# A change to a kernel

A Trainium2 kernel in raw Bass. Each change is traced through the code before it is run; then its result is given, and at the end why.

## The inputs

The reference program's inputs, by name, type and shape:

~~~text
x: float32 [6250, 128]
src: int32 [106250]
dst: int32 [106250]
edge_attr_64: float32 [106250, 64]
L0_gnn_W1: float32 [3, 128, 256]
L0_gnn_b1: float32 [3, 256]
L0_gnn_gamma: float32 [3, 256]
L0_gnn_beta: float32 [3, 256]
L0_gnn_W2: float32 [3, 256, 128]
L0_gnn_b2: float32 [3, 128]
L1_gnn_nw0: float32 [64, 128]
L1_gnn_ew0: float32 [64, 64]
L1_gnn_fnw0: float32 [128, 128]
L1_gnn_fnb0: float32 [128]
L1_gnn_few0: float32 [128, 128]
L1_gnn_feb0: float32 [128]
L1_gnn_g0: float32 [128]
L1_gnn_b0: float32 [128]
L1_gnn_nw1: float32 [64, 128]
L1_gnn_ew1: float32 [64, 128]
L1_gnn_fnw1: float32 [128, 128]
L1_gnn_fnb1: float32 [128]
L1_gnn_few1: float32 [128, 128]
L1_gnn_feb1: float32 [128]
L1_gnn_g1: float32 [128]
L1_gnn_b1: float32 [128]
L1_gnn_nw2: float32 [64, 128]
L1_gnn_ew2: float32 [64, 128]
L1_gnn_fnw2: float32 [128, 128]
L1_gnn_fnb2: float32 [128]
L1_gnn_few2: float32 [128, 128]
L1_gnn_feb2: float32 [128]
L1_gnn_g2: float32 [128]
L1_gnn_b2: float32 [128]
~~~

## The kernel

This version passes the check below. Parts that the changes do not touch are left out, as marked.

~~~python
from contextlib import ExitStack
import concourse.bass as bass
from concourse import mybir
F32, I32, BF16 = mybir.dt.float32, mybir.dt.int32, mybir.dt.bfloat16
ALU = mybir.AluOpType
ACT = mybir.ActivationFunctionType
AX = mybir.AxisListType.X
N, E, D, DE, HID, HALF = 6250, 106250, 128, 64, 256, 64
ROW = D + HALF
L = 3
P = 128
TILE = 125
SPLIT = TILE // 16 * 16
CH = 250
NCH = N // CH
J = 4
GE = P * J
NG = -(-E // GE)
LAST = E - (NG - 1) * GE
W = P // 3
WW = 2 * W
NP = N + WW
GT = NG // 2
RING = 8
NPAIR, SLOTS = NG // 2, RING // 2
# ... lines 26 to 34 left out
class At:
    def __init__(self, base, off):
        self.base, self.off = base, off
    def __sub__(self, lag):
        return At(self.base, self.off - lag)
    def inside(self, n):
        return self.base is not None or 0 <= self.off < n
    def times(self, m, c=0):
        return self.off * m + c if self.base is None else self.base * m + (self.off * m + c)
def pipeline(e, n, unroll, peel, tail, body):
    end = peel + (n - peel - 1) // unroll * unroll
    for i in range(peel):
        body(At(None, i))
    with e.Fori(peel, end, unroll) as base:
        base = e.bass.s_assert_within(base, peel, end - unroll,
                                      skip_runtime_bounds_check_because="the loop counts by its step")
        for u in range(unroll):
            body(At(base, u))
    for i in range(end, n + tail):
        body(At(None, i))
def wait(e, sem, i, m=1, c=None):
    v = i.times(m, m if c is None else c)
    if not isinstance(v, int) or v > 0:
        e.wait_ge(sem, v)
def gnn_kernel(nc, a, out):
    with ExitStack() as ctx:
# ... lines 61 to 66 left out
        x_mid = dram("x_mid", [N, D])
# ... lines 68 to 75 left out
        hid = acc
        x_rows = acc[0:TILE, :, :].rearrange("p k n -> p (k n)")[:, 0:2 * NCH * D].rearrange("p (t d) -> p t d", d=D)
        mid_rows = xT_all[0:TILE, :].rearrange("p (t d) -> p t d", d=D)
# ... lines 79 to 82 left out
        Z0 = sb("Z0", [P, NP])
# ... lines 84 to 87 left out
        onehot = sb("onehot", [P, RING, J, P])
        spare = sb("spare", [P, 4, GE])
# ... lines 90 to 92 left out
        work = sb("work", [P, 6, GE])
# ... lines 94 to 98 left out
        slot = ring[:, :, :, :].rearrange("p s j c -> p s (j c)")
# ... lines 100 to 104 left out
        ident = sb("ident", [P, P])
# ... lines 106 to 117 left out
        cmax = sb("cmax", [P, NCH])
# ... lines 119 to 124 left out
        b1, gam, bet, b2 = params[:, 0:2], params[:, 2:4], params[:, 4:6], params[:, 6:7]
        W1 = params[:, 7:7 + HID]
        W2 = params[:, 7 + HID:7 + 2 * HID].rearrange("p (h m) -> p h m", h=2)
        vecs = sb("vecs", [P, 4 * L])
        ps = [ctx.enter_context(nc.psum_tensor(f"ps{i}", [P, 512], F32)) for i in range(8)]
        def cols(i):
            return bass.ds(i.times(CH), CH) if not isinstance(i.times(CH), int) else slice(i.off * CH, (i.off + 1) * CH)
        def rows_of(t, i):
            v = t.rearrange("(c p k) d -> c p k d", p=TILE, k=2)
            return v[i.off, :, :, :] if i.base is None else v[bass.ds(i.times(1), 1), :, :, :].rearrange("o p k d -> (o p) k d")
        def by_node(v):
# ... lines 136 to 142 left out
        def stores(e, S, names, n):
            for b, name in enumerate(names):
                e.wait_ge(S(name), 32 * len(range(b, n, len(names))))
        def by_sixteens(e, to, of, done, rows=TILE):
            split = rows // 16 * 16
            e.dma_start(to[0:split], of[0:split]).then_inc(done, 16)
            e.dma_start(to[split:rows], of[split:rows]).then_inc(done, 16)
        def begin(e, S):
            e.sem_inc(S("issued"), 1)
        phases = []
        general_phases = []
        TABLE = ["table0", "table1", "table2", "table3"]
# ... lines 155 to 225 left out
        def shift_pe(e, S):
            e.wait_ge(S("max_col"), 1)
            e.transpose(ps[2][0:1, 0:P], small[:, 11:12], ident[:, :]).then_inc(S("max_row"), 1)
            e.wait_ge(S("max_one"), 1)
            e.matmul(ps[3][:, 0:1], ones[:, :], small[0:1, 12:13], start=True, stop=True).then_inc(S("max_all"), 1)
        def shift_dve(e, S):
            e.tensor_reduce(small[:, 11:12], cmax[:, :], AX, ALU.max).then_inc(S("max_col"), 1)
            shift_rest(e, S)
# ... lines 234 to 241 left out
        SHIFT = "max_col max_row max_one max_all shift".split()
        def row_stats(e, S, rows, i, t=None):
            if i.base is None:
                q = i.off if t is None else 2 * i.off + t
                return e.bn_stats(rstat[:, q, :], rows[:, q, :])
            q = bass.ds(i.times(1) if t is None else i.times(2, t), 1)
            return e.bn_stats(rstat[:, q, :].rearrange("p o s -> p (o s)"), rows[:, q, :].rearrange("p o d -> p (o d)"))
        def row_scales(e, S):
# ... lines 250 to 255 left out
            mean, var, diff = (mv[0:TILE, k, :] for k in range(3))
# ... lines 257 to 264 left out
            e.sem_inc(S("var"), 1)
# ... lines 266 to 269 left out
            e.sem_inc(S("norm"), 1)
# ... lines 271 to 285 left out
        def setup_phase():
            TILES = 2 * NCH
            PART = TILES // 5
            STEP = 4
            STEPS = -(-TILES // STEP)
            hrow = [work[0:TILE, b, 0:STEP * D].rearrange("p (k d) -> p k d", k=STEP) for b in range(4)]
# ... lines 292 to 316 left out
            def dve(e, S):
                for k in range(5):
                    at = slice(k * PART, (k + 1) * PART)
# ... lines 320 to 339 left out
            def act(e, S):
                for k in range(5):
                    at = slice(k * PART, (k + 1) * PART)
                    by_sixteens(e, x_rows[:, at, :], a["x"][:, k * PART * D:(k + 1) * PART * D].rearrange("p (t d) -> p t d", d=D), S(f"x{k}"))
                row_roots(e, S)
                for i in range(STEPS):
# ... lines 346 to 348 left out
                    for k, t in enumerate(tiles(i)):
                        ins = e.activation(hrow[i % 4][:, k, :], x_rows[:, t, :], ACT.Relu, bias=sh[0:TILE, t:t + 1],
                                           scale=sc[0:TILE, t:t + 1])
# ... lines 352 to 406 left out
        def general_part(general):
            return {who: (lambda e, S, who=who: general(who, e, S)) for who in ("sync", "pool", "act", "pe", "dve")}
# ... lines 409 to 435 left out
        def turn_rows(bank, rows, width=P):
# ... lines 437 to 510 left out
        def edge_layers_general():
# ... lines 512 to 546 left out
            def sums(e, S, g):
# ... lines 548 to 550 left out
                def add(c, d):
# ... lines 552 to 564 left out
        ALL = "baton all_dst0 all_dst1 all_dst2 all_ea all_term all_cols".split()
# ... lines 566 to 582 left out
        def make_onehot(e, i, onehot):
            g = bass.ds(i.times(1), 1)
            to = rel[:, g, :].rearrange("p o j -> p (o j)").rearrange("p (j o) -> p j o", o=1).broadcast_to([P, J, W])
            at = iota_w[:, 0:W].rearrange("p (o w) -> p o w", o=1).broadcast_to([P, J, W])
# ... lines 587 to 589 left out
        def edges_phase(layer):
# ... lines 591 to 600 left out
            at = SLOTS * 2 * J * WW
            sums = [flat[:, at + b * 4 * WW:at + (b + 1) * 4 * WW].rearrange("p (k w) -> p k w", k=2) for b in range(SLOTS)]
            by_node = [work[0:WW, 4 + b, 0:wide] for b in range(2)]
# ... lines 604 to 654 left out
            def act(e, S):
# ... lines 656 to 660 left out
                def step(i):
                    if i.inside(NPAIR):
                        b = i.off % SLOTS
                        parts = halves(i)
# ... lines 665 to 673 left out
                    if term and (i - 2).inside(NPAIR):
                        k = i - 2
                        for g in range(2):
# ... lines 677 to 679 left out
                            e.activation(term_out[k.off % 2][:, g, :], ps[4 + g][:, :], ACT.Copy).then_inc(S("term"), 1)
                    if (i - 1).inside(NPAIR):
# ... lines 682 to 684 left out
                        e.activation(by_node[k.off % 2], ps[k.off % 2][0:WW, 0:wide], ACT.Copy).then_inc(S("by_node"), 1)
                    c = chunk(i, 3)
                    if c is not None:
                        wait(e, S("W1"), c, 1, SLOTS)
                        for h in range(2):
                            ins = e.activation(hid[:, h, part(c)], ps[6][:, h * 256:h * 256 + HC], ACT.Identity, bias=b1[:, h:h + 1])
                        ins.then_inc(S("hid"), SLOTS)
                pipeline(e, NPAIR, SLOTS, 4 * SLOTS, 3, step)
            def pe(e, S):
                def step(i):
# ... lines 695 to 707 left out
                    if (i - 1).inside(NPAIR):
# ... lines 709 to 711 left out
                        parts = halves(k)
                        wait(e, S("acc" if term else "by_node"), k - 2)
                        wait(e, S("onehot"), k)
                        if attr:
                            wait(e, S("er"), k)
                        for h, (lo, hi) in enumerate(parts):
                            wait(e, S("mexp"), k, 2, h + 1 if len(parts) == 2 else 2)
# ... lines 719 to 730 left out
                    if (i - 2).inside(NPAIR):
                        k = i - 2
                        wait(e, S("by_node"), k)
                        wait(e, S("agg0" if attr else "acc"), k - 2)
                        to, rows = turned(k)[0], by_node[k.off % 2]
# ... lines 736 to 741 left out
                    if c is not None:
# ... lines 743 to 745 left out
                        wait(e, S("hid"), c, 1, 0)
# ... lines 747 to 749 left out
                        ins.then_inc(S("W1"), SLOTS)
                pipeline(e, NPAIR, SLOTS, 4 * SLOTS, 3, step)
            def dve(e, S):
                for t in sums:
                    e.memset(t[:, 0, :], TINY).then_inc(S("zero"), 1)
                    e.memset(t[:, 1, :], 0.0).then_inc(S("zero"), 1)
                e.tensor_copy(columns, iota_w[:, :]).then_inc(S("zero"), 1)
                e.wait_ge(S("zero"), 2 * SLOTS + 1)
                def onehot_of(i):
                    summed(e, S, i - SLOTS)
                    to = rel[:, pair_of(i), :].rearrange("p g j -> p (g j)").rearrange("p (j o) -> p j o", o=1).broadcast_to([P, 2 * J, WW])
                    at = columns.rearrange("p (o w) -> p o w", o=1).broadcast_to([P, 2 * J, WW])
                    e.tensor_tensor(hot[i.off % SLOTS], to, at, ALU.is_equal).then_inc(S("onehot"), 1)
# ... lines 763 to 771 left out
                def step(i):
# ... lines 773 to 776 left out
                    if i.inside(NPAIR):
                        b = i.off % SLOTS
                        parts = halves(i)
                        for h, (lo, hi) in enumerate(parts):
                            wait(e, S("exp"), i, 2, h + 1 if len(parts) == 2 else 2)
                            m = pair_rows[:, b, lo:hi, 0:D]
                            e.scalar_tensor_tensor(out=m, in0=m, scalar=EPS_MSG, in1=pair_rows[:, b, lo:hi, D:2 * D], op0=ALU.add,
                                                   op1=ALU.mult).then_inc(S("mexp"), 2 // len(parts))
                    if (i - late).inside(NPAIR):
# ... lines 786 to 793 left out
                        if attr:
                            wait(e, S("agg0"), k - 1)
                            place = Z0[0:HALF, bass.ds(w, WW)]
                            e.tensor_tensor(place, place, turned(k)[0][2][0:HALF], ALU.add).then_inc(S("agg0"), 1)
# ... lines 798 to 811 left out
                    if c is not None:
                        wait(e, S("hid"), c, 1, SLOTS)
# ... lines 814 to 816 left out
                        ins.then_inc(S("stats"), SLOTS)
                    if (i - late).inside(NPAIR):
                        wait(e, S("quot"), k)
                        wait(e, S("node"), k - 1)
                        e.tensor_tensor(acc[:, 0, bass.ds(w, WW)], aggr[b], xT_all[:, bass.ds(w, WW)],
                                        ALU.add).then_inc(S("node"), 1)
                pipeline(e, NPAIR, SLOTS, 4 * SLOTS, late, step)
                e.wait_ge(S("stats"), NHC * SLOTS)
            names = ["params", "kept", "over", "quot", "node", "issued", "er", "exp", "e0", "agg0", "mexp", "acc", "sums", "zero",
                     "onehot", "idx", "W1", "hid", "stats", "by_node", "turned"] + ["few_e0", "term"] + [f"{n}{s}" for n in ("ea", "term_out") for s in range(4)]
            def general_sync(e, S):
                e.dma_start(params[:, :], a["params"][layer, :, :]).then_inc(S("params"), 16)
                edges_general(attr, term)("sync", e, S)
                e.wait_ge(S("params"), 16)
            general = general_part(edges_general(attr, term))
            general["sync"] = general_sync
            return (("edges", names, dict(sync=sync, pool=pool, act=act, pe=pe, dve=dve)),
                    ("general edges", ["issued", "params", "quot"] + ALL, general))
        def nodes_phase(last, whole):
            left = [(NHC * HC + n * REST, REST) for n in range(3)]
            left = [(c * HC, HC) for c in range(NHC)] + left if whole else left
# ... lines 838 to 846 stand in the diff
                    begin(e, S)
                    e.tensor_copy(xT[:, cols(i)], xc[i.off % 4]).then_inc(S("x_kept"), 1)
                pipeline(e, NCH, 4, 4, 0, step)
            def dve(e, S):
                for n, (at, width) in enumerate(left):
                    e.wait_ge(S("hid"), n + 1)
# ... lines 853 to 858 stand in the diff
                    v[0] += 1
                    ins.then_inc(S("scale"), 1)
                    e.wait_ge(S("scale"), v[0])
                then(e.tensor_copy(stat6[:, :, :, :], stat[:, :, :].rearrange("p h (c s) -> p h c s", s=RING)[:, :, :, 0:6]))
                for h in range(2):
                    then(e.bn_aggr(mv[:, h, 0:2], stat6[:, h, :, :].rearrange("p c s -> p (c s)")))
                mean, var = (mv[:, 0:2, k] for k in range(2))
                then(e.tensor_scalar(sc[:, 0:2], var, EPS, None, ALU.add))
                e.sem_inc(S("var"), 1)
                e.wait_ge(S("root"), 1)
                then(e.reciprocal(sc[:, 0:2], sc[:, 0:2]))
                then(e.tensor_tensor(sc[:, 0:2], sc[:, 0:2], gam[:, :], ALU.mult))
# ... lines 871 to 913 stand in the diff
                    for h in range(2):
                        ins = e.activation(hid[:, h, at:at + width], ps[n % 5][:, h * 256:h * 256 + width], ACT.Identity,
                                           bias=b1[:, h:h + 1])
                    ins.then_inc(S("hid"), 1)
                e.wait_ge(S("var"), 1)
                e.activation(sc[:, 0:2], sc[:, 0:2], ACT.Sqrt).then_inc(S("root"), 1)
                e.wait_ge(S("norm"), 1)
                def out_rows(i):
                    if i.inside(NCH):
                        wait(e, S("W2"), i - 4)
                        for h in range(2):
                            ins = e.activation(hr[i.off % 4][:, h, :], hid[:, h, cols(i)], ACT.Relu,
                                               bias=sh[:, h:h + 1], scale=sc[:, h:h + 1])
                        ins.then_inc(S("hr"), 1)
                pipeline(e, NCH, 4, 4, 0, out_rows)
            def pe(e, S):
                for n, (at, width) in enumerate(left):
                    if n >= 5:
                        e.wait_ge(S("hid"), n - 4)
                    for h in range(2):
# ... lines 934 to 939 stand in the diff
                        wait(e, S("x_new"), i - 4)
                        for h in range(2):
                            ins = e.matmul(ps[i.off % 4][:, 0:CH], W2[:, h, :], hr[i.off % 4][:, h, :],
                                           start=(h == 0), stop=(h == 1))
                        ins.then_inc(S("W2"), 1)
                    if (i - 1).inside(NCH):
                        k = i - 1
                        wait(e, S("x_new"), k)
                        wait(e, S("rows"), k - 4)
                        for t in range(2):
# ... lines 950 to 969 stand in the diff
                    begin(e, S)
# ... lines 971 to 977 stand in the diff
                phases.append(made[0])
                general_phases.append(made[1])
        def hidden_phase():
            nrow = [ring[0:TILE, 4 + b, 2, 0:2 * D].rearrange("p (k d) -> p k d", k=2) for b in range(4)]
# ... lines 982 to 988 stand in the diff
                def step(i):
                    if (i - 1).inside(NCH):
                        k = i - 1
                        wait(e, S("n"), k)
                        wait(e, S("xc"), k - 2)
                        for t in range(2):
                            ins = e.transpose(ps[k.off % 2][:, t * TILE:(t + 1) * TILE], nrow[k.off % 4][:, t, :],
                                              ident[0:TILE, 0:TILE])
                        ins.then_inc(S("n_turn"), 1)
                    if (i - 2).inside(NCH):
                        k = i - 2
                        wait(e, S("xc"), k)
                        wait(e, S("h0"), k - 2)
                        e.matmul(ps[2 + k.off % 2][:, 0:CH], lin["nw0"][:, :], xc[k.off % 2], start=True, stop=True).then_inc(S("nw0"), 1)
                    if (i - 3).inside(NCH):
                        k = i - 3
                        wait(e, S("h0"), k)
                        wait(e, S("y"), k - 1)
                        e.matmul(ps[4][:, 0:CH], lin["fnw0"][:, :], Z0[:, cols(k)], start=True, stop=True).then_inc(S("fnw0"), 1)
                    if (i - 5).inside(NCH):
                        k = i - 5
                        wait(e, S("x1"), k)
                        wait(e, S("h1"), k - 1)
                        e.matmul(ps[5][:, 0:CH], nw1_pair[:, :], x1[k.off % 4], start=True, stop=True).then_inc(S("nw1"), 1)
                        wait(e, S("h1_rows"), k - 2)
                        for t in range(2):
                            nodes = slice(k.times(CH, t), k.times(CH, CH), 2)
                            to = ps[6 + k.off % 2][0:TILE, t * ROW:(t + 1) * ROW]
                            e.matmul(to[:, 0:D], Z0[:, nodes], few0_h[:, :], start=True, stop=True)
                            ins = e.matmul(to[:, D:ROW], x1[k.off % 4][:, t:CH:2], nw1_pair[:, 0:HALF],
                                           start=True, stop=True)
                        ins.then_inc(S("by_node"), 1)
                for i in range(NCH + 5):
                    step(At(None, i))
            def act(e, S):
                row_roots(e, S)
                def step(i):
# ... lines 1026 to 1035 stand in the diff
                        wait(e, S("by_node"), k - 4)
                        e.activation(x1[k.off % 4], ps[4][:, 0:CH], ACT.Relu, bias=bias(0, 0)).then_inc(S("y"), 1)
                    if (i - 5).inside(NCH):
# ... lines 1039 to 1045 stand in the diff
                row_scales(e, S)
                e.wait_ge(S("by_group"), 1)
                def step(i):
                    if (i - 1).inside(NCH):
                        k = i - 1
# ... lines 1051 to 1056 stand in the diff
                        e.tensor_scalar(x1[k.off % 4], x1[k.off % 4], bias(0, 2), bias(0, 3), ALU.mult, ALU.add).then_inc(S("x1"), 1)
                    if (i - 6).inside(NCH):
                        k = i - 6
                        b = k.off % 4
                        wait(e, S("by_node"), k)
                        wait(e, S(TABLE[b]), k, 8, -8 * b)
# ... lines 1063 to 1084 stand in the diff
                    begin(e, S)
                    e.tensor_tensor(parts[b][:, :, 2, :], rest[b % 2], parts[b][:, :, 1, :], ALU.subtract).then_inc(S("low"), 1)
                for i in range(NCH):
                    step(At(None, i))
                e.memset(Z1[0:HALF, N:NP], 0.0).then_inc(S("z"), 1)
                e.memset(Z2[:, N:NP], 0.0).then_inc(S("z"), 1)
                e.wait_ge(S("z"), 2 * NCH + 2)
            def sync(e, S):
                e.wait_ge(S("zero"), 1)
                e.dma_start(h_parts[N:N + W, :, :].rearrange("r k d -> r (k d)"), zero).then_inc(S("zeros"), 16)
                def step(i):
                    if i.inside(NCH):
                        wait(e, S("h1_rows"), i)
                        begin(e, S)
                        by_sixteens(e, rows_of(h_table, i), hrow[i.off % 4], S(TABLE[i.off % 4]))
                    if (i - 1).inside(NCH):
                        k = i - 1
                        b = k.off % 4
# ... lines 1103 to 1115 stand in the diff
            rows = ring[:, :, :, 0:ROW]
            left = xT_all[:, RING * GE:(RING + 1) * GE].rearrange("p (j c) -> p j c", j=J)
            parts = [[xT_all[:, (RING + 1) * GE + (3 * b + q) * GE // 2:(RING + 1) * GE + (3 * b + q + 1) * GE // 2]
                      .bitcast(BF16).rearrange("p (j c) -> p j c", j=J) for q in range(3)] for b in range(2)]
            onehot_b = onehot[:, :, :, :].rearrange("p s j w -> p (s j w)").bitcast(BF16).rearrange("p (s j w) -> p s j w", s=RING, j=J)
            TAG = "h"
            y, z = params[:, 0:HC], params[:, 256:256 + HC]
            HALVES = HC // 2
            xm = stat[0:HALVES, :, :].rearrange("p h c -> p (h c)")[:, 0:2 * D]
            def chunk(t, at):
                t = t - at
                c = t - BEHIND
                return c if t.off % RING == 0 and (t.base is not None or 0 <= c.off < NHC * RING) else None
            def part(c):
                return slice(c.times(31), c.times(31) + HC) if c.base is None else bass.ds(c.times(31), HC)
            def nodes_of(t, c):
                return t[part(c), :].rearrange("(p k) d -> p (k d)", k=2)
            def sync(e, S):
                def step(i):
                    if i.inside(NG):
                        s = i.off % RING
                        wait(e, S("turn2"), i - RING)
# ... lines 1138 to 1143 stand in the diff
                        w = e.value_load(starts[0:1, at], min_val=0, max_val=N - 1)
                        for q in range(3):
                            e.dma_start(window[q * W:(q + 1) * W, s, :], h_parts[bass.ds(w, W), q, :]).then_inc(S(f"window{s}"), 16)
                        e.dma_start(X1[s], e0_few[at, :, :].rearrange("o p q -> (o p) q")).then_inc(S(f"term{s}"), 16)
                    c = chunk(i, 18)
                    if c is not None:
                        wait(e, S("out"), c, 1, RING)
                        begin(e, S)
                        by_sixteens(e, nodes_of(out, c), xm, S("stored"), HALVES)
                    c = chunk(i, 11)
                    if c is not None:
                        wait(e, S("stored"), c, 4, 0)
                        begin(e, S)
                        by_sixteens(e, xm, nodes_of(x_mid, c), S("mid_in"), HALVES)
                pipeline(e, NG, RING, 5 * RING, 11, step)
# ... lines 1159 to 1164 left out
            def turn(e, S, i, bank, c0, out_rows, w0):
# ... lines 1166 to 1171 left out
            def pe(e, S):
                def step(i):
                    if i.inside(NG):
# ... lines 1175 to 1179 left out
                        turn(e, S, i, ps[0], 0, P, 0).then_inc(S("turn1"), 1)
# ... lines 1181 to 1188 left out
                    if (i - 2).inside(NG):
# ... lines 1190 to 1192 left out
                        turn(e, S, k, ps[3], D, HALF, D).then_inc(S("turn2"), 1)
# ... lines 1194 to 1206 left out
                    if (i - 7).inside(NG):
                        k = i - 7
                        s = k.off % RING
                        wait(e, S("low"), k)
                        wait(e, S("agg"), k - 1, 2)
                        wait(e, S("onehot"), k)
# ... lines 1213 to 1223 left out
                    if c is not None:
                        wait(e, S("x2"), c, 1, RING)
                        e.matmul(ps[4][0:HALF, 0:HC], lin["nw2"][:, 0:HALF], y, start=True, stop=True).then_inc(S("nw2"), RING)
# ... lines 1227 to 1237 left out
            def act(e, S):
                first_indices(e, S)
                def by_edge(k, bank, c0, name):
                    return e.activation(ring[:, k.off % RING, :, c0:c0 + HALF],
                                        bank[:, :].rearrange("p (j c) -> p j c", j=J)[:, :, 0:HALF], ACT.Relu).then_inc(S(name), 1)
                def step(i):
                    if i.inside(NG):
# ... lines 1245 to 1248 left out
                        e.activation(A[i.off % 2], X1[i.off % RING], ACT.Relu, bias=bias(0, 1)).then_inc(S("A"), 1)
# ... lines 1250 to 1252 left out
                    if (i - 6).inside(NG):
                        k = i - 6
                        wait(e, S("left"), k)
                        e.activation(parts[k.off % 2][1], left, ACT.Copy).then_inc(S("mid"), 1)
                    if (i - 5).inside(NG):
# ... lines 1258 to 1260 left out
                        e.activation(parts[k.off % 2][0], ring[:, k.off % RING, :, ROW:ROW + D], ACT.Copy).then_inc(S("high"), 1)
                    if (i - 3).inside(NG):
# ... lines 1263 to 1265 left out
                        e.activation(C[k.off % 2], ps[5][:, :], ACT.Relu, bias=bias(1, 1)).then_inc(S("C"), 1)
# ... lines 1267 to 1270 left out
                    if c is not None:
                        wait(e, S("fnw1"), c, 1, RING)
                        e.activation(y, ps[4][:, 0:HC], ACT.Relu, bias=bias(1, 0)).then_inc(S("y"), RING)
                    c = chunk(i, 6)
                    if c is not None:
                        wait(e, S("nw2"), c, 1, RING)
                        e.activation(Z2[0:HALF, part(c)], ps[4][0:HALF, 0:HC], ACT.Relu).then_inc(S("h2"), RING)
                    c = chunk(i, 8)
                    if c is not None:
                        wait(e, S("fnw2"), c, 1, RING)
                        e.activation(z, ps[4][:, 0:HC], ACT.Relu, bias=bias(2, 0)).then_inc(S("z"), RING)
                pipeline(e, NG, RING, 4 * RING, 6, step)
            def dve(e, S):
# ... lines 1284 to 1288 left out
                def step(i):
# ... lines 1290 to 1293 left out
                    if i.inside(NG):
# ... lines 1295 to 1297 left out
                        e.tensor_tensor(X1[s], X1[s], ps[0][:, :], ALU.add).then_inc(S("X1"), 1)
# ... lines 1299 to 1304 left out
                    if c is not None:
                        wait(e, S("y"), c, 1, RING)
                        e.tensor_scalar(y, y, bias(1, 2), bias(1, 3), ALU.mult, ALU.add).then_inc(S("x2"), RING)
                    c = chunk(i, 9)
                    if c is not None:
                        wait(e, S("z"), c, 1, RING)
                        e.tensor_scalar(z, z, bias(2, 2), bias(2, 3), ALU.mult, ALU.add).then_inc(S("x3"), RING)
                    c = chunk(i, 10)
                    if c is not None:
                        wait(e, S("turn3"), c, 1, RING)
                        wait(e, S("mid_in"), c, 4, 32)
                        e.tensor_tensor(xm, xm, ps[4][0:HALVES, 0:2 * D], ALU.add).then_inc(S("out"), RING)
                    if (i - 8).inside(NG):
# ... lines 1318 to 1321 left out
                        for half, Z in ((slice(0, HALF), Z1), (slice(HALF, P), Z2)):
                            place = Z[half, bass.ds(w, W)]
                            e.tensor_tensor(place, place, ps[7][half, 0:W], ALU.add).then_inc(S("agg"), 1)
                    if (i - 4).inside(NG):
                        k = i - 4
                        wait(e, S("sums"), k - RING)
                        make_onehot(e, k, onehot_b).then_inc(S("onehot"), 1)
                    if (i - 6).inside(NG):
                        k = i - 6
                        wait(e, S("mid"), k)
                        e.tensor_tensor(parts[k.off % 2][2], left, parts[k.off % 2][1], ALU.subtract).then_inc(S("low"), 1)
                    if (i - 5).inside(NG):
                        k = i - 5
                        wait(e, S("high"), k)
                        wait(e, S("low"), k - 1)
                        e.tensor_tensor(left, ring[:, k.off % RING, :, ROW:ROW + D], parts[k.off % 2][0],
                                        ALU.subtract).then_inc(S("left"), 1)
                pipeline(e, NG, RING, 4 * RING, 8, step)
# ... lines 1340 to 1347 stand in the diff
            y = [work[:, b, 0:HC] for b in range(2)]
            z = [work[:, b, 256:256 + HC] for b in range(2)]
            xm = [work[:, 2 + b, 0:2 * D] for b in range(3)]
            def rows_at(t, at, width):
                return t[at:at + width, :].rearrange("(p k) d -> p (k d)", k=2)
            def pe(e, S):
                def step(i):
                    if i < len(left):
                        at, width = left[i]
                        if i >= 2:
                            e.wait_ge(S("y"), i - 1)
                        e.matmul(ps[i % 2][:, 0:width], lin["fnw1"][:, :], Z1[:, at:at + width], start=True, stop=True).then_inc(S("fnw1"), 1)
                    if 0 <= i - 1 < len(left):
                        k = i - 1
                        at, width = left[k]
# ... lines 1363 to 1367 left out
                    if 0 <= i - 2 < len(left):
                        k = i - 2
                        at, width = left[k]
# ... lines 1371 to 1373 left out
                        e.matmul(ps[4 + k % 2][:, 0:width], lin["fnw2"][:, :], Z2[:, at:at + width], start=True, stop=True).then_inc(S("fnw2"), 1)
                    if 0 <= i - 3 < len(left):
# ... lines 1376 to 1382 left out
                        ins.then_inc(S("turn"), 1)
                for i in range(len(left) + 3):
                    step(i)
            def act(e, S):
                def step(i):
                    if i < len(left):
# ... lines 1389 to 1392 left out
                        e.activation(y[i % 2][:, 0:width], ps[i % 2][:, 0:width], ACT.Relu, bias=bias(1, 0)).then_inc(S("y"), 1)
                    if 0 <= i - 1 < len(left):
                        k = i - 1
                        at, width = left[k]
                        e.wait_ge(S("nw2"), k + 1)
                        e.activation(Z2[0:HALF, at:at + width], ps[2 + k % 2][0:HALF, 0:width], ACT.Relu).then_inc(S("h2"), 1)
                    if 0 <= i - 2 < len(left):
# ... lines 1400 to 1402 left out
                        if k >= 2:
                            e.wait_ge(S("turn"), k - 1)
                        e.activation(z[k % 2][:, 0:width], ps[4 + k % 2][:, 0:width], ACT.Relu, bias=bias(2, 0)).then_inc(S("z"), 1)
                for i in range(len(left) + 2):
                    step(i)
            def dve(e, S):
                def step(i):
                    if i < len(left):
# ... lines 1411 to 1413 left out
                        e.tensor_scalar(t, t, bias(1, 2), bias(1, 3), ALU.mult, ALU.add).then_inc(S("x2"), 1)
                    if 0 <= i - 2 < len(left):
# ... lines 1416 to 1418 left out
                        e.tensor_scalar(t, t, bias(2, 2), bias(2, 3), ALU.mult, ALU.add).then_inc(S("x3"), 1)
                    if 0 <= i - 3 < len(left):
                        k = i - 3
                        rows = left[k][1] // 2
                        e.wait_ge(S("turn"), k + 1)
                        e.wait_ge(S(f"mid{k % 3}"), 32 * (k // 3 + 1))
                        e.tensor_tensor(xm[k % 3][0:rows, :], xm[k % 3][0:rows, :], ps[6 + k % 2][0:rows, 0:2 * D], ALU.add).then_inc(S("out"), 1)
                for i in range(len(left) + 3):
                    step(i)
            def sync(e, S):
                def load(k):
                    at, width = left[k]
# ... lines 1431 to 1433 left out
                for k in range(len(left)):
                    at, width = left[k]
                    e.wait_ge(S("out"), k + 1)
                    begin(e, S)
                    by_sixteens(e, rows_at(out, at, width), xm[k % 3], S(f"stored{k % 3}"), width // 2)
# ... lines 1439 to 1443 left out
            names = "issued fnw1 nw2 fnw2 turn y h2 z x2 x3 out mid0 mid1 mid2 stored0 stored1 stored2".split()
            return ("output", names, dict(sync=sync, act=act, pe=pe, dve=dve))
        for made in ((hidden_phase(),) * 2, edge_layers_phase(), [output_phase(whole) for whole in (False, True)]):
            phases.append(made[0])
            general_phases.append(made[1])
        bar = sem("bar")
        most = max(len(used) for _, used, _ in phases + general_phases)
        shared = [[sem(f"phase{turn}_sem{k}") for k in range(most)] for turn in range(2)]
# ... lines 1452 to 1458 stand in the diff
                return shared[turn][used.index(name)]
            return S
        block = ctx.enter_context(nc.Block())
        def program(e, who):
            met = [0]
            def meet():
                met[0] += 1
                e.drain()
# ... lines 1467 to 1470 left out
            def run(list_of_phases):
                for name, used, parts in list_of_phases:
                    if who == "sync" and done:
                        last, turn = done[-1]
                        S = names_of(last, turn)
                        for n in last:
# ... lines 1477 to 1550 left out
~~~

## The check

Each version is built for the chip and then run in the instruction-level simulator with its race detector on. The run must end, and the outputs must be finite and agree with the reference within bounds. A version can fail by a data race, a semaphore race, a deadlock, NaN or inf, wrong values, a read of memory that it has not written, or a refusal by the build. The simulator fills memory that was never written with NaN and refuses most reads of bytes that still belong to an earlier tile.

## Change 1, to the kernel above

~~~diff
--- before.py
+++ after.py
@@ -838,9 +838,21 @@
             first = 0 if whole else NHC
             hr = [work[:, b, 0:2 * CH].rearrange("p (h n) -> p h n", h=2) for b in range(4)]
             xc = [work[:, 4 + b // 2, b % 2 * 256:b % 2 * 256 + CH] for b in range(4)]
+            to_add = [work[0:TILE, 4, b * 256:(b + 1) * 256].rearrange("p (k d) -> p k d", k=2) for b in range(2)]
             hrow = [ring[0:TILE, b, 0, 0:2 * D].rearrange("p (k d) -> p k d", k=2) for b in range(4)]
+            b2_cols, b2_rows = (spare[:, 3, k * P:k * P + n] for k, n in ((0, TILE), (1, D)))
+            def tiles_of(i):
+                return slice(2 * i.off, 2 * i.off + 2) if i.base is None else bass.ds(i.times(2), 2)
             def pool(e, S):
                 if last:
+                    for i in range(NCH):
+                        k = At(None, i)
+                        if i % 5 == 0:
+                            e.wait_ge(S(f"x_in{i // 5}"), 32)
+                        wait(e, S("x_new"), k)
+                        begin(e, S)
+                        e.tensor_tensor(mid_rows[:, tiles_of(k), :], mid_rows[:, tiles_of(k), :], hrow[i % 4],
+                                        ALU.add).then_inc(S("rows"), 1)
                     return
                 def step(i):
                     wait(e, S("x_new"), i)
@@ -853,6 +865,11 @@
                     for h in range(2):
                         c = (first + n) * RING
                         e.bn_stats(stat[:, h, c:c + 6], hid[:, h, at:at + width]).then_inc(S("stats"), 1)
+                if last:
+                    e.tensor_copy(b2_cols, b2.broadcast_to([P, TILE])).then_inc(S("b2_cols"), 1)
+                    e.wait_ge(S("b2_rows"), 1)
+                    e.tensor_copy(b2_rows[0:TILE, :], ps[7][0:TILE, 0:D]).then_inc(S("b2_kept"), 1)
+                    e.wait_ge(S("b2_kept"), 1)
                 e.wait_ge(S("stats"), 2 * len(left))
                 v = [0]
                 def then(ins):
@@ -871,43 +888,47 @@
                 then(e.tensor_tensor(sh[:, 0:2], mean, sc[:, 0:2], ALU.mult))
                 then(e.tensor_tensor(sh[:, 0:2], bet[:, :], sh[:, 0:2], ALU.subtract))
                 e.sem_inc(S("norm"), 1)
+                def last_rows(i):
+                    if i.inside(NCH):
+                        wait(e, S("W2"), i)
+                        wait(e, S("rows"), i - 4)
+                        e.tensor_tensor(to_add[i.off % 2], ps[i.off % 4][0:TILE, 0:2 * D].rearrange("p (k d) -> p k d", k=2),
+                                        b2_rows[0:TILE, :].rearrange("p (o d) -> p o d", o=1).broadcast_to([TILE, 2, D]),
+                                        ALU.add).then_inc(S("with_b2"), 1)
+                    if (i - 1).inside(NCH):
+                        k = i - 1
+                        wait(e, S("with_b2"), k)
+                        e.tensor_scalar(hrow[k.off % 4], to_add[k.off % 2], 0.0, None, ALU.max).then_inc(S("x_new"), 1)
+                    if (i - 3).inside(NCH):
+                        k = i - 3
+                        wait(e, S("rows"), k)
+                        for t in range(2):
+                            row_stats(e, S, mid_rows, k, t).then_inc(S("row_stats"), 1)
                 def out_rows(i):
                     if i.inside(NCH):
                         b = xc[i.off % 4]
                         wait(e, S("W2"), i)
                         wait(e, S("turn"), i - 4)
-                        if not last:
-                            wait(e, S("x_kept"), i - 4)
-                            wait(e, S("cmax"), i - 4)
+                        wait(e, S("x_kept"), i - 4)
+                        wait(e, S("cmax"), i - 4)
                         e.tensor_scalar(b, ps[i.off % 4][:, 0:CH], b2[:, :], 0.0, ALU.add, ALU.max).then_inc(S("x_new"), 1)
-                    if not last and (i - 2).inside(NCH):
+                    if (i - 2).inside(NCH):
                         k = i - 2
                         wait(e, S("turn"), k)
                         wait(e, S(TABLE[k.off % 4]), k, 8, -8 * (k.off % 4))
                         e.tensor_copy(hrow[k.off % 4], ps[4 + k.off % 4][0:TILE, 0:2 * D].rearrange("p (k d) -> p k d", k=2)
                                       ).then_inc(S("rows"), 1)
-                    if last and (i - 2).inside(NCH):
-                        k = i - 2
-                        at = slice(2 * k.off, 2 * k.off + 2) if k.base is None else bass.ds(k.times(2), 2)
-                        wait(e, S("turn"), k)
-                        e.tensor_tensor(mid_rows[:, at, :], mid_rows[:, at, :],
-                                        ps[4 + k.off % 4][0:TILE, 0:2 * D].rearrange("p (k d) -> p k d", k=2), ALU.add).then_inc(S("rows"), 1)
-                    if last and (i - 3).inside(NCH):
-                        k = i - 3
-                        wait(e, S("rows"), k)
-                        for t in range(2):
-                            row_stats(e, S, mid_rows, k, t).then_inc(S("row_stats"), 1)
-                    if not last and (i - 1).inside(NCH):
+                    if (i - 1).inside(NCH):
                         k = i - 1
                         wait(e, S("x_new"), k)
                         c = slice(k.off, k.off + 1) if k.base is None else bass.ds(k.times(1), 1)
                         e.tensor_reduce(cmax[:, c], xc[k.off % 4], AX, ALU.max).then_inc(S("cmax"), 1)
                 if last:
-                    e.wait_ge(S("x_in"), 32)
-                pipeline(e, NCH, 4, 8, 3 if last else 2, out_rows)
-                if not last:
-                    e.wait_ge(S("cmax"), NCH)
-                    shift_dve(e, S)
+                    pipeline(e, NCH, 4, 8, 3, last_rows)
+                    return
+                pipeline(e, NCH, 4, 8, 2, out_rows)
+                e.wait_ge(S("cmax"), NCH)
+                shift_dve(e, S)
             def act(e, S):
                 for n, (at, width) in enumerate(left):
                     e.wait_ge(S("W1"), n + 1)
@@ -934,6 +955,17 @@
                         ins = e.matmul(ps[n % 5][:, h * 256:h * 256 + width], W1[:, h * P:(h + 1) * P], acc[:, 0, at:at + width],
                                        start=True, stop=True)
                     ins.then_inc(S("W1"), 1)
+                if last:
+                    e.wait_ge(S("b2_cols"), 1)
+                    e.matmul(ps[7][0:TILE, 0:D], b2_cols, ident[:, :], start=True, stop=True).then_inc(S("b2_rows"), 1)
+                def last_rows(i):
+                    wait(e, S("hr"), i)
+                    wait(e, S("with_b2"), i - 4)
+                    for t in range(2):
+                        for h in range(2):
+                            ins = e.matmul(ps[i.off % 4][0:TILE, t * D:(t + 1) * D], hr[i.off % 4][:, h, t:CH:2], W2[:, h, :],
+                                           start=(h == 0), stop=(h == 1))
+                    ins.then_inc(S("W2"), 1)
                 def out_rows(i):
                     if i.inside(NCH):
                         wait(e, S("hr"), i)
@@ -950,20 +982,22 @@
                             ins = e.transpose(ps[4 + k.off % 4][0:TILE, t * D:(t + 1) * D],
                                               xc[k.off % 4][:, t:CH:2], ident[:, :])
                         ins.then_inc(S("turn"), 1)
+                if last:
+                    pipeline(e, NCH, 4, 8, 0, last_rows)
+                    return
                 pipeline(e, NCH, 4, 8, 1, out_rows)
-                if not last:
-                    shift_pe(e, S)
+                shift_pe(e, S)
             def sync(e, S):
                 if last:
-                    by_sixteens(e, mid_rows, a["x"].rearrange("p (t d) -> p t d", d=D), S("x_in"))
+                    for k in range(5):
+                        at = slice(10 * k, 10 * (k + 1))
+                        by_sixteens(e, mid_rows[:, at, :], a["x"][:, 10 * k * D:10 * (k + 1) * D].rearrange("p (t d) -> p t d", d=D),
+                                    S(f"x_in{k}"))
                     def keep(i):
                         wait(e, S("rows"), i)
                         begin(e, S)
-                        t = slice(2 * i.off, 2 * i.off + 2) if i.base is None else bass.ds(i.times(2), 2)
-                        by_sixteens(e, rows_of(x_mid, i), mid_rows[:, t, :], S("mid_out"))
+                        by_sixteens(e, rows_of(x_mid, i), mid_rows[:, tiles_of(i), :], S("lasting_mid"))
                     pipeline(e, NCH, 4, 4, 0, keep)
-                    e.wait_ge(S("mid_out"), 32 * NCH)
-                    e.wait_ge(S("x_in"), 32)
                     return
                 def step(i):
                     wait(e, S("rows"), i)
@@ -971,7 +1005,7 @@
                     by_sixteens(e, rows_of(msg_table, i), hrow[i.off % 4], S(TABLE[i.off % 4]))
                 pipeline(e, NCH, 4, 4, 0, step)
                 stores(e, S, TABLE, NCH)
-            names = "W1 hid issued mid_out x_in row_stats x_new x_kept stats scale var root norm W2 turn cmax hr rows".split() + TABLE + SHIFT
+            names = "W1 hid issued x_in0 x_in1 x_in2 x_in3 x_in4 b2_cols b2_rows b2_kept with_b2 row_stats x_new x_kept stats scale var root norm W2 turn cmax hr rows".split() + TABLE + SHIFT
             return ("nodes", names, dict(sync=sync, pool=pool, act=act, pe=pe, dve=dve))
         for layer in range(L):
             for made in (edges_phase(layer), [nodes_phase(layer == L - 1, whole) for whole in (False, True)]):
@@ -982,7 +1016,8 @@
             hrow = [ring[0:TILE, 4 + b, 0:2, 0:ROW] for b in range(4)]
             xc = [work[:, 0, b * 256:b * 256 + CH] for b in range(2)]
             x1 = [work[:, 1 + b // 2, b % 2 * 256:b % 2 * 256 + CH] for b in range(4)]
-            parts = [slot[0:TILE, b, 0:3 * ROW].bitcast(BF16).rearrange("p (k q d) -> p k q d", k=2, q=3) for b in range(4)]
+            kept_parts = onehot[0:TILE, :, :, :].rearrange("p s j w -> p (s j w)")
+            parts = [kept_parts[:, b * 3 * ROW:(b + 1) * 3 * ROW].bitcast(BF16).rearrange("p (k q d) -> p k q d", k=2, q=3) for b in range(4)]
             rest = [spare[0:TILE, b, 0:2 * ROW].rearrange("p (k d) -> p k d", k=2) for b in range(2)]
             zero = spare[0:W, 2, 0:3 * ROW // 2].bitcast(BF16)
             def pe(e, S):
@@ -1026,10 +1061,13 @@
                     if i.inside(NCH):
                         wait(e, S("n_turn"), i - 4)
                         normalized(e, mid_rows, i, nrow[i.off % 4]).then_inc(S("n"), 1)
-                    if (i - 2).inside(NCH):
-                        k = i - 2
-                        wait(e, S("nw0"), k)
-                        e.activation(Z0[HALF:P, cols(k)], ps[2 + k.off % 2][HALF:P, 0:CH], ACT.Relu).then_inc(S("h0"), 1)
+                    if (i - 6).inside(NCH):
+                        k = i - 6
+                        b = k.off % 4
+                        wait(e, S("few_rows"), k)
+                        wait(e, S("h1_rows"), k)
+                        wait(e, S(f"lasting_parts{b}"), k, 8, -8 * b)
+                        e.activation(parts[b][:, :, 0, :], hrow[b], ACT.Copy).then_inc(S("high"), 1)
                     if (i - 3).inside(NCH):
                         k = i - 3
                         wait(e, S("fnw0"), k)
@@ -1039,7 +1077,7 @@
                         k = i - 5
                         wait(e, S("nw1"), k)
                         e.activation(Z1[HALF:P, cols(k)], ps[5][HALF:P, 0:CH], ACT.Relu).then_inc(S("h1"), 1)
-                pipeline(e, NCH, 4, 8, 5, step)
+                pipeline(e, NCH, 4, 12, 6, step)
             def dve(e, S):
                 e.memset(zero, 0.0).then_inc(S("zero"), 1)
                 e.tensor_tensor(odd_rel, odd_rel, steps_of_pairs, ALU.subtract).then_inc(S("by_group"), 1)
@@ -1051,6 +1089,10 @@
                         wait(e, S("n_turn"), k)
                         wait(e, S("nw0"), k - 2)
                         e.tensor_copy(in_order(xc[k.off % 2]), by_node(ps[k.off % 2][:, 0:CH])).then_inc(S("xc"), 1)
+                    if (i - 2).inside(NCH):
+                        k = i - 2
+                        wait(e, S("nw0"), k)
+                        e.tensor_scalar(Z0[HALF:P, cols(k)], ps[2 + k.off % 2][HALF:P, 0:CH], 0.0, None, ALU.max).then_inc(S("h0"), 1)
                     if (i - 4).inside(NCH):
                         k = i - 4
                         wait(e, S("y"), k)
@@ -1063,22 +1105,20 @@
                         new = ps[6 + k.off % 2][0:TILE, 0:2 * ROW].rearrange("p (k d) -> p k d", k=2)
                         e.tensor_copy(hrow[b][:, :, 0:D], new[:, :, 0:D]).then_inc(S("few_rows"), 1)
                         e.tensor_scalar(hrow[b][:, :, D:ROW], new[:, :, D:ROW], 0.0, None, ALU.max).then_inc(S("h1_rows"), 1)
-                        wait(e, S("few_rows"), k)
-                        wait(e, S("h1_rows"), k)
-                        wait(e, S(f"hp{b}"), k, 8, -8 * b)
-                        e.tensor_copy(parts[b][:, :, 0, :], hrow[b]).then_inc(S("high"), 1)
-                        wait(e, S("high"), k, 2, 1)
+                    if (i - 7).inside(NCH):
+                        k = i - 7
+                        wait(e, S("high"), k)
                         wait(e, S("low"), k - 2)
-                        e.tensor_tensor(rest[b % 2], hrow[b], parts[b][:, :, 0, :], ALU.subtract).then_inc(S("high"), 1)
-                pipeline(e, NCH, 4, 12, 6, step)
+                        e.tensor_tensor(rest[k.off % 2], hrow[k.off % 4], parts[k.off % 4][:, :, 0, :], ALU.subtract).then_inc(S("rest"), 1)
+                pipeline(e, NCH, 4, 12, 7, step)
             def pool(e, S):
                 def step(i):
                     b = i.off % 4
                     begin(e, S)
                     e.memset(Z1[0:HALF, cols(i)], 0.0).then_inc(S("z"), 1)
                     e.memset(Z2[:, cols(i)], 0.0).then_inc(S("z"), 1)
-                    wait(e, S("high"), i, 2)
-                    wait(e, S(f"hp{b}"), i, 8, -8 * b)
+                    wait(e, S("rest"), i)
+                    wait(e, S(f"lasting_parts{b}"), i, 8, -8 * b)
                     begin(e, S)
                     e.tensor_copy(parts[b][:, :, 1, :], rest[b % 2]).then_inc(S("mid"), 1)
                     wait(e, S("mid"), i)
@@ -1103,13 +1143,15 @@
                         wait(e, S("low"), k)
                         begin(e, S)
                         by_sixteens(e, rows_of(h_parts[0:N, :, :].rearrange("r q d -> r (q d)"), k),
-                                    parts[b].rearrange("p k q d -> p k (q d)"), S(f"hp{b}"))
+                                    parts[b].rearrange("p k q d -> p k (q d)"), S(f"lasting_parts{b}"))
                 pipeline(e, NCH, 4, 8, 1, step)
                 stores(e, S, TABLE, NCH)
-                stores(e, S, ["hp0", "hp1", "hp2", "hp3"], NCH)
+                e.wait_ge(S("lasting_mid"), 32 * NCH)
                 e.wait_ge(S("zeros"), 16)
-            names = "issued by_group var root scale norm n n_turn xc nw0 fnw0 nw1 by_node h0 y h1 x1 few_rows h1_rows high mid low zero zeros z hp0 hp1 hp2 hp3".split() + TABLE
+            names = "issued by_group var root scale norm n n_turn xc nw0 fnw0 nw1 by_node h0 y h1 x1 few_rows h1_rows high rest mid low zero zeros z".split() + TABLE
             return ("hidden", names, dict(sync=sync, pool=pool, act=act, pe=pe, dve=dve))
+        def parts_stored(e, S):
+            stores(e, S, [f"lasting_parts{b}" for b in range(4)], NCH)
         def edge_layers_phase():
             X1 = [xT_all[:, s * GE:(s + 1) * GE] for s in range(RING)]
             A, X2, C = ([work[:, 2 * n + b, :] for b in range(2)] for n in range(3))
@@ -1138,6 +1180,8 @@
                         begin(e, S)
                         wait(e, S("one_hotT"), i - 4)
                         begin(e, S)
+                        if i.base is None and i.off == 0:
+                            parts_stored(e, S)
                         at = bass.ds(i.times(1), 1)
                         src = rel_rows[at, :, :].rearrange("o j p -> o (j p)").broadcast_to([3 * W, GE])
                         e.dma_start(relb[:, i.off % 4, :], src).then_inc(S(f"rel{i.off % 4}"), 16)
@@ -1340,8 +1384,13 @@
             names = ["issued", "idx", "high", "left", "mid", "low", "sums", "one_hotT", "onehot", "X1", "X2", "turn1", "turn2", "few1", "A", "C",
                      "ew1", "ew2", "e1", "e2", "agg", "fnw1", "nw2", "fnw2", "turn3", "y", "h2", "z", "x2", "x3", "out", "mid_in", "stored"] + [f"{n}{s}" for n in ("window", "term") for s in range(RING)] + \
                     [f"rel{s}" for s in range(4)]
+            general = general_part(edge_layers_general())
+            def general_sync(e, S):
+                parts_stored(e, S)
+                edge_layers_general()("sync", e, S)
+            general["sync"] = general_sync
             return (("edge layers", names, dict(sync=sync, pool=pool, act=act, pe=pe, dve=dve)),
-                    ("general edge layers", ["issued"] + ALL, general_part(edge_layers_general())))
+                    ("general edge layers", ["issued"] + ALL, general))
         def output_phase(whole):
             left = [(NHC * HC + n * REST, REST) for n in range(3)]
             left = [(c * HC, HC) for c in range(NHC)] + left if whole else left
@@ -1452,7 +1501,7 @@
         gather_sems = {}
         def names_of(used, turn):
             def S(name):
-                if name.startswith("gather"):
+                if name.startswith(("gather", "lasting")):
                     if name not in gather_sems:
                         gather_sems[name] = sem(name)
                     return gather_sems[name]
~~~

### Trace

1. The diff, in order.
- Nodes, last layer, names: `to_add` in `work[...,4,...]`, `hrow` in `ring`, `b2_cols`/`b2_rows` in `spare[:,3]`, and `tiles_of`.
- Nodes pool: adds `hrow` into `mid_rows` and increments `rows`.
- Nodes DVE: builds a row form of b2 through `ps[7]`. `last_rows` replaces the last branch of `out_rows`.
- Nodes PE: one b2 matmul, and row-form W2 matmuls into `ps[0..3]`.
- Nodes sync: `x_in` becomes `x_in0..4`, and `mid_out` becomes `lasting_mid`, no longer awaited here.
- Hidden: `parts` moves from `slot` to `onehot`; `h0` moves from ACT to DVE; `high` moves to ACT; new `rest`; `hp{b}` becomes `lasting_parts{b}`.
- Edge layers: sync calls `parts_stored` at trip 0; the general sync also calls it.
- `names_of`: names that begin with `lasting` are kept across phases.

2. Row-form values. `b2_cols` is b2 repeated over 125 columns. With `ident` as the moving operand, `ps[7][m, n]` = b2[n], which is the row wanted. It occupies columns 0..124 of `spare` row 3 and `b2_rows` occupies 128..255, so they are disjoint. PE waits `b2_cols` 1, DVE waits `b2_rows` 1 before reading, and then `b2_kept` 1. The W1 matmuls use `ps[n % 5]`, so bank 7 is not shared with them.
`hr[...][:, h, t:CH:2]` has 125 columns, so the product with `W2[:, h, :]` is [125, 128]: nodes 2p+t of the chunk, which is the (c p k) order of `rows_of`. Can the start at t=1 damage t=0? The Trainium skill's PSUM page says that a start clears the bank's bits and not its data; group t=0 is already finished, so its data stays.

3. PSUM reuse in `last_rows`. PE waits `with_b2` for i-4: at i=4 a value of 1, so DVE has read `ps[0]` of trip 0. DVE waits `W2` i. The first `hr` comes after `norm`, hence after every `hid` and so after ACT's reads of the W1 banks. The DVE add takes one PSUM and one SBUF tensor, which is legal.

4. `hrow` and `to_add`. `x_new` k writes `hrow[k % 4]` in DVE step k+1, after step k has waited `rows` k-4; pool's read for k-4 is therefore complete. Pool waits `x_new` k, so its read follows the write.
`to_add[k % 2]` is written at step k, awaited through `with_b2` k, read at step k+1 and rewritten at step k+2. Is the rewrite ordered against the read? Both are on VectorE, and no semaphore for that read is awaited. The skill's Vector page describes strict FIFO and a drain in which the next op does not start until the pipe empties; its stale case is a read after a write, not a write after a read. In steady state two `bn_stats` also stand between them. For k=0, step 1 has no `bn_stats`, and the write at step 2 follows `x_new` 0 directly. The remaining doubt is small.

5. `mid_rows`. Five loads of 10 tiles each cover 50 tiles, and each pair raises `x_in{k}` to 32. Pool waits `x_in{i // 5}` at i=0,5,10,15,20; chunk i uses tiles 2i and 2i+1, so chunk 4 uses tiles 8 and 9, still part 0. Chunk 24 uses 48 and 49, part 4. Sync's store and DVE's `bn_stats` both wait `rows` k. Pool touches SBUF only. DVE trip i waits `rows` i-4, which needs `x_new` i-4 from step i-3: no cycle.

6. Stores of x_mid left in flight. `lasting_mid` collects 32*25 = 800, and hidden's sync waits 800 before it ends. In hidden, the printed code only reads `mid_rows` (`normalized`). The overwrite of `xT_all` by `X1` and the `x_mid` loads come in the next phase, after the barrier. The name is absent from the nodes list, so the clearing loop over a phase's names does not reach it.

7. Hidden `parts`. The view holds 4*3*192 = 2304 of 4096 fp32 columns; 576 fp32 are 1152 bf16 = 2*3*192. ACT's `high` waits `few_rows` k, `h1_rows` k and `lasting_parts{b}` of 8k-8b: k=4, b=0 gives 32, one store; k=8 gives 64; k=24 gives 192. Pool has the same wait. DVE's `rest` waits `high` k and `low` k-2; pool waits `rest`. DVE rewrites `hrow[b]` for k+4 in step k+10, after waiting `high` k in step k+7, so ACT's read is done. The RAW of `hrow` by `rest` is closed through `high` k, because ACT waited both DVE writes.

8. Deadlock in hidden. PE step i needs ACT and DVE results of steps up to i-1 (`n` i-1, `xc` i-2, `h0` i-3, `x1` i-5, `h1_rows` i-7). DVE step i needs PE step i (`n_turn` i-1, `nw0` i-2) and ACT step i-1 (`y` i-4, `high` i-7). ACT step i needs DVE step i (`h1_rows` i-6) and PE step i. `high` i-6 also needs the store of i-10, which needs `rest` i-10 of DVE step i-3. PE, DVE, ACT is a valid order in each step, so no cycle appears. The tails reach i=30 for ACT and i=31 for DVE, covering k=24. The loop runs from 12 to 24, with slots fixed by multiples of 4.
`h0` on DVE reads `ps[2..3][64:128]` and writes `Z0[64:128]`, both in one quadrant; PE waits `h0` k-2 before reusing the bank.

9. Edge layers against unfinished stores. `parts_stored` waits 224, 192, 192, 192. It stands on sync before the trip-0 load of `relb`, and so before every `window` load: reads of `h_parts` are ordered. Can DVE overwrite `onehot` while a store reads it? `make_onehot` k=0 runs in DVE step 4 with only a `sums` wait. In step 0 DVE adds `ps[0]` to `X1[0]`; `X1[0]` is loaded by sync after `parts_stored`. The waits just above that add are left out, but its two operands come from that load and from `turn1`. With them, DVE reaches step 4 only after the stores have landed. Whether some unprinted pool or DVE line touches `onehot` earlier cannot be seen.

10. General path and semaphores. The general sync waits first; how the other engines hang on `baton` is not printed. The nodes list stays far below the 53 names of the edge layers, so the shared arrays do not grow. Five lasting semaphores are added. Whether they are reset at the end of the program is unprinted.

11. Weighing. No certain fault is found. The riskiest new access is the write of `onehot` in edge layers under late `parts` stores, closed by `parts_stored(e, S)` ahead of the `X1` load on which DVE's step 0 depends. Next are the rewrite of `to_add` on one engine and the unprinted general path. The forecast is a pass.

Verdict before the run: it passes the check (chance of passing: 77 in 100).

### Result

The version failed with a data race.

~~~text
RaceCondition: Single-core race (core 0)
WRITE(work) without proper synchronization with prior op READ(work) which is DVE instruction #2685, but this WRITE is only synchronized with DVE instructions through #2683.
Prior Instruction I-22623 : DVE TensorScalarPtr wait:S[phase0_sem11]>=1 out=[dt.float32@ring_set:[[10240, 125], [1, 256]]] in=[dt.float32@work_set+2048:[[3072, 125], [1, 256]], 0] op0=AluOpType.max reverse0=False op1=AluOpType.bypass reverse1=False apply_transpose=False is_tensor_scalar_addr=False is_scalar_tensor_tensor=False is_tensor_tensor_scan=False negate_second_output=False  update:S[phase0_sem13]++1
Current Instruction I-22625 : DVE TensorTensor wait:S[phase0_sem20]>=3 out=[dt.float32@work_set+2048:[[3072, 125], [1, 256]]] in=[dt.float32@ps2_set:[[512, 125], [1, 256]], dt.float32@spare_set+1664:[[2048, 125], [0, 2], [1, 128]]] op=AluOpType.add  update:S[phase0_sem11]++1
~~~

## Trying a fix

Step 4 raised this: #2685 is `with_b2` (`sem11`) of trip 2, waiting `W2` (`sem20`) at 3; it rewrites `to_add[0]`, `work_set+2048`. Trip 0's maximum, updating `x_new` (`sem13`), read it; DVE is synchronized only through #2683. The rewrite needs `x_new` of `i - 2`.

~~~diff
--- before.py
+++ after.py
@@ -893,4 +893,5 @@
                         wait(e, S("W2"), i)
                         wait(e, S("rows"), i - 4)
+                        wait(e, S("x_new"), i - 2)
                         e.tensor_tensor(to_add[i.off % 2], ps[i.off % 4][0:TILE, 0:2 * D].rearrange("p (k d) -> p k d", k=2),
                                         b2_rows[0:TILE, :].rearrange("p (o d) -> p o d", o=1).broadcast_to([TILE, 2, D]),
~~~

At trip 2 the new wait asks for `x_new` at 1, which the maximum of trip 0 gives in step 1; later trips keep the same distance, so each rewrite of `to_add` follows its read and no cycle arises. In hidden, `low` already guards the reuse of `hrow` and `rest`. What remains is a fault hidden behind this one: the late stores of `parts`, the general path, or the lasting semaphores. Chance of passing: 80 in 100.

The patched version passed the check.

The run confirms that waiting for `x_new` of `i - 2` closes the fault, and the check shows no second one; the patched version was not run on a chip. The patch cures it and keeps the whole change, giving up issuing the add before that maximum has completed. One reading is false: "#2685 is `with_b2`". In the message #2685 is the "prior op READ(work)", the maximum of trip 0.

## Why change 1 failed

As the message applies the rule, DVE's queue order is not synchronization; a wait or an explicit drain must prove the read done. Before the change the last layer had no `to_add`: one `tensor_scalar` wrote `xc[i.off % 4]`, and `wait(e, S("turn"), i - 4)` proved its reader done. Harm on a chip is not run and unclear: the Vector page measures stale read-after-write, not this order, and says an instruction that is not held starts earlier.

The trace in hindsight. Step 4 went wrong. It asked the right question, noted that "no semaphore for that read is awaited", and then closed on strict FIFO and the drain. That assumed that VectorE order counts as ordering for the race detector. The drain passage it used also says that the drain is not a data-visibility fence and that a next op that is not held starts earlier, which the step left out. Strict FIFO is stated on the PSUM and TensorE pages, not on the Vector page that the step credits.

The count was short too: k=1 also has no `bn_stats` between, since `(i - 3).inside(NCH)` first holds at step 3, where the `bn_stats` come after the add. Setting the slot distance, 2, against the lag in `wait(e, S("rows"), i - 4)` would have shown the gap for every trip from 2 on, where a slot is first reused. The patched version closes it with a wait whose lag is 2.

Step 7 has a smaller omission: it closes ACT's read of `hrow` but not DVE's own read in `rest`. That one is ordered, because `wait(e, S("low"), k - 2)` in step k+9 proves `low` k before the rewrite in step k+10. Step 8 is also loose in saying "both in one quadrant": partitions 64 to 127 span two quadrants, and the start quadrant of the two operands is the same. Nothing in the failure rests on it.

To carry over. When a change adds a rotating buffer written and read on one VectorE queue, compare its slot count with the lag of the wait that proves the old read done; two slots with a lag of four leave the rewrite unordered under this check.
